# A change to a kernel

A Trainium2 kernel in raw Bass. Each change is traced through the code before it is run; then its result is given, and at the end why.

## The inputs

From the reference program:

~~~python
kernel_name = 'mk_gnn_resnorm_d4_gnn_r32_c24c62'
~~~

The reference program's inputs, by name, type and shape:

~~~text
x: float32 [50000, 128]
src: int32 [25000]
dst: int32 [25000]
edge_weight1: float32 [25000, 1]
node_vec: float32 [50000]
L0_gnn_W: float32 [128, 128]
L0_gnn_att: float32 [1, 8, 32]
L1_gnn_fc11_w: float32 [128, 128]
L1_gnn_fc11_b: float32 [128]
L1_gnn_fc12_w: float32 [128, 128]
L1_gnn_fc12_b: float32 [128]
L1_gnn_fc13_w: float32 [128, 128]
L1_gnn_fc13_b: float32 [128]
L1_gnn_conv1_w: float32 [128, 128]
L1_gnn_conv1_b: float32 [128]
L1_gnn_fc21_w: float32 [128, 128]
L1_gnn_fc21_b: float32 [128]
L1_gnn_fc22_w: float32 [128, 128]
L1_gnn_fc22_b: float32 [128]
L1_gnn_fc23_w: float32 [128, 128]
L1_gnn_fc23_b: float32 [128]
L1_gnn_conv2_w: float32 [128, 128]
L1_gnn_conv2_b: float32 [128]
L2_gnn_Wq: float32 [128, 128]
L2_gnn_Wk: float32 [128, 128]
L2_gnn_Wv: float32 [128, 128]
L2_gnn_Wo: float32 [128, 128]
L2_gnn_bo: float32 [128]
L2_gnn_Wf1: float32 [128, 512]
L2_gnn_bf1: float32 [512]
L2_gnn_Wf2: float32 [512, 128]
L2_gnn_bf2: float32 [128]
L2_gnn_g1: float32 [128]
L2_gnn_b1: float32 [128]
L2_gnn_g2: float32 [128]
L2_gnn_b2: float32 [128]
L3_gnn_Ws0: float32 [128, 128]
L3_gnn_Wn0: float32 [128, 128]
L3_gnn_b0: float32 [128]
L3_gnn_Ws1: float32 [128, 128]
L3_gnn_Wn1: float32 [128, 128]
L3_gnn_b1: float32 [128]
L3_gnn_Ws2: float32 [128, 128]
L3_gnn_Wn2: float32 [128, 128]
L3_gnn_b2: float32 [128]
~~~

## The kernel

This version passes the check below. Parts that the changes do not touch are left out, as marked.

~~~python
from contextlib import ExitStack, contextmanager
import concourse.bass as bass
from concourse import mybir
ALU = mybir.AluOpType
ACT = mybir.ActivationFunctionType
F32 = mybir.dt.float32
F16 = mybir.dt.float16
I32 = mybir.dt.int32
P = 128
D = 128
N = 50000
E = 25000
TB = 4
BLK = TB * P
NODE_BLOCKS = -(-N // BLK)
NPAD = NODE_BLOCKS * BLK
# ... lines 17 to 43 left out
def run_blocks(eng, blocks, body, unroll=2):
    first = 4
    for b in range(first):
        body(b, b % unroll, b // unroll)
    rounds = (blocks - first) // unroll
    with eng.Fori(0, rounds) as i:
        for s in range(unroll):
            body(i * unroll + (first + s), s, i + first // unroll)
    for b in range(first + rounds * unroll, blocks):
        body(b, b % unroll, b // unroll)
def back(lag, b, s, turn, unroll=4):
    return b - lag, (s - lag) % unroll, turn - 1 if s < lag else turn
def later(b, lag=2):
    return not isinstance(b, int) or b >= lag
def block_rows(table, b):
    return table[bass.ds(b * BLK, BLK), :].rearrange("(p j) c -> p j c", j=TB)
def as_row(v):
    return v.rearrange("(a c) -> a c", a=1)
def setup(nc, k, x, src, dst, edge_w, node_vec, w):
    R = len(k.vec_names)
    with phase(nc, "setup") as (sb, ps, sem):
# ... lines 65 to 139 left out
        def _(pool):
# ... lines 141 to 150 left out
            def gather_nv(b, s, turn):
                pool.wait_ge(staged, b + 1)
                pool.nop(nofuse=True)
# ... lines 154 to 156 left out
            run_blocks(pool, EDGE_BLOCKS, gather_nv)
# ... lines 158 to 181 left out
        def _(dve):
# ... lines 183 to 219 left out
            for i, (a, b) in enumerate((("fc11_b", "conv1_b"), ("fc21_b", "conv2_b"))):
                a, b = k.vec_names.index(a), k.vec_names.index(b)
                dve.tensor_tensor(k.bsum[:, i:i + 1], k.vec[:, a:a + 1], k.vec[:, b:b + 1], ALU.add).then_inc(sums, 1)
# ... lines 223 to 238 left out
            run_blocks(dve, EDGE_BLOCKS, keep)
# ... lines 240 to 243 left out
def sort_edges(nc, k, which):
    pay, key_dram, out = k.payload[which], k.key_dram[which], k.sorted_dram[which]
    with phase(nc, f"sort{which}") as (sb, ps, sem):
# ... lines 247 to 265 left out
        total = ps("total", [P, 512])
# ... lines 267 to 278 left out
        def _(sp):
# ... lines 280 to 283 left out
            run_blocks(sp, EDGE_BLOCKS, load_rows)
# ... lines 285 to 290 left out
        def _(dve):
# ... lines 292 to 303 left out
            run_blocks(dve, EDGE_BLOCKS, count)
            dve.wait_ge(counted, TILES)
            dve.tensor_copy(counts[:, :], total[:, 0:NCOL]).then_inc(step, 1)
# ... lines 307 to 309 left out
            dve.tensor_tensor_scan(col_sum[:, 1:NCOL + 1], k.ones[:, 0:NCOL], sums[:, 0, 0:NCOL], 0.0, ALU.mult, ALU.add).then_inc(step, 1)
            dve.wait_ge(step, 3)
            dve.tensor_tensor(start[:, :], sums[:, 1, 0:NCOL], col_sum[:, 0:NCOL], ALU.add).then_inc(step, 1)
            def stage(b, s):
                dve.tensor_copy(key_now[:, s, :], pay[:, bass.ds(b * TB, TB), 0]).then_inc(keys_staged, 1)
            def place_block(b, s, turn):
# ... lines 316 to 336 left out
                dve.scalar_tensor_tensor(place[:, s, :], found[:, s, :], 1.0, rank[:, s, :], ALU.add, ALU.add).then_inc(cargo_ready, 1)
                dve.tensor_copy(cargo[:, s, :, :], pay[:, bass.ds(b * TB, TB), :]).then_inc(cargo_ready, 1)
            run_blocks(dve, EDGE_BLOCKS, place_block)
        @block.tensor
        def _(pe):
            def count(b, s, turn):
                for j in range(TB):
                    pe.wait_ge(onehots, b * (2 * TB) + 2 * (j + 1))
                    pe.matmul(total[:, 0:NCOL], oh_part[:, s, j, :], oh_col[:, s, j, :],
                              start=isinstance(b, int) and b == 0 and j == 0, stop=False, skip_group_check=True).then_inc(counted, 1)
            run_blocks(pe, EDGE_BLOCKS, count)
# ... lines 348 to 351 left out
            pe.matmul(total[:, 0:NCOL], k.ident[:, :], start[:, :], start=True, stop=False, skip_group_check=True).then_inc(added, 1)
            def place_block(b, s, turn):
                for j in range(TB):
# ... lines 355 to 359 left out
                    pe.matmul(total[:, 0:NCOL], oh_part[:, s, j, :], oh_col[:, s, j, :], start=False, stop=False,
# ... lines 361 to 365 left out
            run_blocks(pe, EDGE_BLOCKS, place_block)
        @block.scalar
        def _(act):
            def keep(b, s, turn):
                for j in range(TB):
# ... lines 371 to 373 left out
                    act.copy(base[:, j % 2, :], total[:, 0:NCOL]).then_inc(base_ready, 1)
                    act.wait_ge(turned_ok, b * TB + (j + 1))
                    act.copy(oh_turned[:, j % 2, :], turned[:, j % 2, 0:P]).then_inc(turned_kept, 1)
            run_blocks(act, EDGE_BLOCKS, keep)
        @block.gpsimd
        def _(pool):
            def send(b, s, turn):
                pool.wait_ge(cargo_ready, b * 2 + 2)
                pool.nop(nofuse=True)
# ... lines 383 to 385 left out
            run_blocks(pool, EDGE_BLOCKS, send)
# ... lines 387 to 389 left out
def sorted_lists(nc, k, which):
    table = k.sorted_dram[which]
    with phase(nc, f"lists{which}") as (sb, ps, sem):
# ... lines 393 to 404 left out
        def _(sp):
            for i in range(3):
                first = (1, 0, 2)[i]
                sp.dma_start(words[:, i, :, :, :].rearrange("t h p w -> t h (p w)"),
                             table[first:first + EPAD, :].rearrange("(h t p) w -> t h (p w)", h=2, p=P)).then_inc(loaded, 16)
# ... lines 410 to 418 left out
        def _(dve):
# ... lines 420 to 431 left out
            dve.tensor_tensor(idx[:, 2], diff[:, :, :], spare[:, :, :], ALU.add).then_inc(step, 1)
# ... lines 433 to 455 left out
def scatter_add_rows(pool, target, rows, index, done):
    for j in range(TB):
        pool.indirect_dma_start(out=target, out_offset=bass.IndirectOffsetOnAxis(ap=index[:, j:j + 1], axis=0),
                                in_=rows[:, j * D:(j + 1) * D], in_offset=None, bounds_check=ROWS - 1, oob_is_err=True,
                                compute_op=ALU.add).then_inc(done, 16)
def edge_pool_program(pool, gathers, end_index, target, y, stage, sems):
    index_ready, rows_used, rows_in, y_ready, sent = sems
    END = len(gathers)
    def gather(b, s, count):
        if later(b):
            pool.wait_ge(rows_used, b - 1)
        for i, (_, index, _) in enumerate(gathers):
# ... lines 468 to 470 left out
        pool.nop(nofuse=True)
        for i, (source, _, rows) in enumerate(gathers):
            gather_rows(pool, source, rows[:, s, :], stage[:, s, i, :], rows_in[s])
    def scatter(b, s, turn, count):
# ... lines 475 to 479 left out
        pool.nop(nofuse=True)
        scatter_add_rows(pool, target, y[:, s, :], stage[:, s, END, :], sent[s])
# ... lines 482 to 489 left out
    with pool.Fori(0, pairs) as i:
# ... lines 491 to 500 left out
def attend_layer0(nc, k, x):
    target = k.table[0]
    with phase(nc, "layer0") as (sb, ps, sem):
# ... lines 504 to 517 left out
        inv_done, out_done, turned_out = sem("inv_done"), sem("out_done"), sem("turned_out")
# ... lines 519 to 521 left out
        def _(pool):
            edge_pool_program(pool, [(x, k.at_key[0], xs_rows), (x, k.at_other[0], xd_rows)], k.at_end[0], target, y, stage,
                              (index_ready, rows_used, rows_in, y_ready, sent))
        @block.sync
        def _(sp):
            def load(b, s, turn):
# ... lines 528 to 532 left out
            run_blocks(sp, EDGE_BLOCKS, load)
        @block.tensor
        def _(pe):
# ... lines 536 to 551 left out
            def turn_out(b, s):
# ... lines 553 to 557 left out
                ins.then_inc(turned_out, 1)
# ... lines 559 to 562 left out
            run_blocks(pe, EDGE_BLOCKS, both)
            turn_out(EDGE_BLOCKS - 1, (EDGE_BLOCKS - 1) % 2)
        @block.scalar
        def _(act):
            def keep_y(b, s, turn):
                act.wait_ge(turned_out, b + 1)
# ... lines 569 to 571 left out
            def body(b, s, turn):
# ... lines 573 to 581 left out
                if later(b, 1):
                    keep_y(b - 1, 1 - s, turn if s else turn - 1)
            run_blocks(act, EDGE_BLOCKS, body)
            keep_y(EDGE_BLOCKS - 1, (EDGE_BLOCKS - 1) % 2, (EDGE_BLOCKS - 1) // 2)
        @block.vector
        def _(dve):
            def body(b, s, turn):
# ... lines 589 to 605 left out
                first = isinstance(b, int) and b == 0
                dve.tensor_tensor_scan(asum[:, s, :], same[:, s, :], alpha[:, :], 0.0 if first else asum[:, 1 - s, BLK - 1:BLK],
                                       ALU.mult, ALU.add).then_inc(asum_done, 1)
                dve.wait_ge(msg_done, b + 1)
                dve.tensor_tensor_scan(osum[:, s, :], same[:, s, :], msg[:, :], 0.0 if first else osum[:, 1 - s, BLK - 1:BLK],
                                       ALU.mult, ALU.add).then_inc(osum_done, 1)
# ... lines 612 to 617 left out
                if later(b):
                    dve.wait_ge(turned_out, b - 1)
                dve.scalar_tensor_tensor(out[:, s, :], inv[:, :], 1e-16, osum[:, s, :], ALU.add, ALU.mult).then_inc(out_done, 1)
            run_blocks(dve, EDGE_BLOCKS, body)
        block.__exit__(None, None, None)
def aggregate(nc, k, title, source, target, weight, relu, mean):
    with phase(nc, title) as (sb, ps, sem):
# ... lines 625 to 628 left out
        msg, total = sb("msg", [P, 2, BLK]), sb("total", [P, 2, BLK])
# ... lines 630 to 634 left out
        msg_done, total_done, multiplied = sem("msg_done"), sem("total_done"), sem("multiplied")
        ones_set, count_done, inv_done, avg_done = sem("ones_set"), sem("count_done"), sem("inv_done"), sem("avg_done")
        sums, sums_done = (avg, avg_done) if mean else (total, total_done)
# ... lines 638 to 641 left out
        def _(pool):
            edge_pool_program(pool, [(source, k.at_other[1], rows)], k.at_end[1], target, y, stage,
                              (index_ready, rows_used, rows_in, y_ready, sent))
        @block.sync
        def _(sp):
            def load(b, s, turn):
# ... lines 648 to 653 left out
            run_blocks(sp, EDGE_BLOCKS, load)
        @block.tensor
        def _(pe):
            def body(b, s, turn):
# ... lines 658 to 668 left out
                ins.then_inc(multiplied, 1)
            run_blocks(pe, EDGE_BLOCKS, body)
        @block.scalar
        def _(act):
            def body(b, s, turn):
                act.wait_ge(multiplied, b + 1)
# ... lines 675 to 677 left out
            run_blocks(act, EDGE_BLOCKS, body)
        @block.vector
        def _(dve):
            if mean:
                dve.memset(ones[:, :], 1.0).then_inc(ones_set, 1)
                dve.wait_ge(ones_set, 1)
            def body(b, s, turn):
                first = isinstance(b, int) and b == 0
                dve.wait_ge(rows_used, b + 1)
                dve.wait_ge(lines_in[s], turn * (16 * lines) + 16 * lines)
                if later(b):
                    dve.wait_ge(total_done, b - 1)
                if mean:
                    if relu:
                        dve.tensor_scalar(msg[:, s, :], p_x[:, s, :], 0.0, None, ALU.max).then_inc(msg_done, 1)
                    else:
                        dve.tensor_copy(msg[:, s, :], p_x[:, s, :]).then_inc(msg_done, 1)
                elif relu:
                    dve.scalar_tensor_tensor(msg[:, s, :], p_x[:, s, :], 0.0, wrow[:, s, :], ALU.max, ALU.mult).then_inc(msg_done, 1)
                else:
                    dve.tensor_tensor(msg[:, s, :], p_x[:, s, :], wrow[:, s, :], ALU.mult).then_inc(msg_done, 1)
                if mean:
                    if later(b, 1):
                        dve.wait_ge(inv_done, b)
                        dve.wait_ge(count_done, b)
                    dve.tensor_tensor_scan(count[:, s, :], same[:, s, :], ones[:, :], 0.0 if first else count[:, 1 - s, BLK - 1:BLK],
                                           ALU.mult, ALU.add).then_inc(count_done, 1)
                dve.wait_ge(msg_done, b + 1)
                if later(b, 1):
                    dve.wait_ge(total_done, b)
                if later(b):
                    dve.wait_ge(multiplied, b - 1)
                dve.tensor_tensor_scan(total[:, s, :], same[:, s, :], msg[:, s, :], 0.0 if first else total[:, 1 - s, BLK - 1:BLK],
                                       ALU.mult, ALU.add).then_inc(total_done, 1)
                if mean:
                    dve.wait_ge(count_done, b + 1)
                    if later(b, 1):
                        dve.wait_ge(avg_done, b)
                    dve.reciprocal(inv[:, :], count[:, s, :]).then_inc(inv_done, 1)
                    dve.wait_ge(inv_done, b + 1)
                    dve.wait_ge(total_done, b + 1)
# ... lines 719 to 724 stand in the diff
            return sb(name, [P, 2, BLK])
        xs_rows, xd_rows, xs, xd, same, y, out = (two(n) for n in ("xs_rows", "xd_rows", "xs", "xd", "same", "y", "out"))
        vs, vd, ssum, osum = (two(n) for n in ("vs", "vd", "ssum", "osum"))
        stage = sb("stage", [P, 2, 3, TB], I32)
        def one(name):
            return sb(name, [P, BLK])
        kd, dot1, dot0, self_score, reset, best = (one(n) for n in ("kd", "dot1", "dot0", "self_score", "reset", "best"))
        neg_self, weights, keep_w, pv, gv, vsum, den, inv, norm = (one(n) for n in ("neg_self", "weights", "keep_w", "pv", "gv", "vsum", "den", "inv", "norm"))
        top = sb("top", [P, 2, BLK + 1])
        gap = sb("gap", [P, 3, BLK])
        ex = sb("ex", [P, 3, BLK])
        p_s, p_d, p_qs, p_kd, p_qd, p_vs, p_vd, p_y = (ps(n, [P, 512]) for n in ("p_s", "p_d", "p_qs", "p_kd", "p_qd", "p_vs", "p_vd", "p_y"))
        index_ready, rows_used, y_ready = sem("index_ready"), sem("rows_used"), sem("y_ready")
        rows_in, sent, lines_in = ([sem(f"{n}{s}") for s in range(2)] for n in ("rows_in", "sent", "lines_in"))
        x_ready, qk_done, v_done, kd_ready, v_ready = sem("x_ready"), sem("qk_done"), sem("v_done"), sem("kd_ready"), sem("v_ready")
        dots_done, scored, self_ready = sem("dots_done"), sem("scored"), sem("self_ready")
        den_done, inv_done, norm_done = sem("den_done"), sem("inv_done"), sem("norm_done")
        step, out_done, multiplied, gaps_done, ex_done = sem("step"), sem("out_done"), sem("multiplied"), sem("gaps_done"), sem("ex_done")
        block = nc.Block()
        block.__enter__()
        @block.gpsimd
        def _(pool):
            edge_pool_program(pool, [(source, k.at_other[1], xs_rows), (source, k.at_key[1], xd_rows)], k.at_end[1], target, y, stage,
                              (index_ready, rows_used, rows_in, y_ready, sent))
        @block.sync
        def _(sp):
            def load(b, s, turn):
                if later(b):
                    sp.wait_ge(out_done, b - 1)
                sp.dma_start(same[:, s, :], as_row(k.same_dram[1][bass.ds(b * BLK, BLK)]).to_broadcast([P, BLK])).then_inc(lines_in[s], 16)
            run_blocks(sp, EDGE_BLOCKS, load)
        @block.tensor
        def _(pe):
            def products(b, s, turn):
                pe.wait_ge(rows_in[s], turn * (32 * TB) + 32 * TB)
                if later(b, 1):
                    pe.wait_ge(gaps_done, b)
                for rows, out_ in ((xs_rows, p_s), (xd_rows, p_d)):
# ... lines 763 to 772 left out
                pe.matmul(p_vd[:, :], k.W["Wv"], xd[:, s, :], start=True, stop=True).then_inc(v_done, 1)
# ... lines 774 to 776 left out
            def project(b, s):
# ... lines 778 to 782 left out
                ins.then_inc(multiplied, 1)
# ... lines 784 to 787 left out
            run_blocks(pe, EDGE_BLOCKS, both)
            project(EDGE_BLOCKS - 1, (EDGE_BLOCKS - 1) % 2)
        @block.scalar
        def _(act):
            def keep_y(b, s, turn):
                act.wait_ge(multiplied, b + 1)
# ... lines 794 to 796 left out
            def body(b, s, turn):
                act.wait_ge(rows_used, b + 1)
                if later(b):
                    act.wait_ge(v_done, b - 1)
# ... lines 801 to 806 left out
                act.wait_ge(v_done, b + 1)
# ... lines 808 to 819 left out
                if later(b, 1):
                    keep_y(b - 1, 1 - s, turn if s else turn - 1)
            run_blocks(act, EDGE_BLOCKS, body)
            keep_y(EDGE_BLOCKS - 1, (EDGE_BLOCKS - 1) % 2, (EDGE_BLOCKS - 1) // 2)
        @block.vector
        def _(dve):
# ... lines 826 to 832 left out
            def finish(b, s):
# ... lines 834 to 838 left out
                if later(b):
                    dve.wait_ge(multiplied, b - 1)
                dve.tensor_tensor(out[:, s, :], norm[:, :], vd[:, s, :], ALU.subtract).then_inc(out_done, 1)
            def body(b, s, turn):
                first = isinstance(b, int) and b == 0
# ... lines 844 to 859 left out
                if not first:
# ... lines 861 to 864 left out
                did(dve.tensor_tensor_scan(top[:, s, 1:BLK + 1], reset[:, :], best[:, :], top[:, s, 0:1], ALU.add, ALU.max))
# ... lines 866 to 874 left out
                if not first:
# ... lines 876 to 886 left out
                did(dve.tensor_tensor_scan(ssum[:, s, :], keep_w[:, :], weights[:, :], 0.0 if first else ssum[:, 1 - s, BLK - 1:BLK],
                                           ALU.mult, ALU.add))
                settle()
                did(dve.tensor_tensor_scan(osum[:, s, :], keep_w[:, :], vsum[:, :], 0.0 if first else osum[:, 1 - s, BLK - 1:BLK],
                                           ALU.mult, ALU.add))
                dve.tensor_scalar(den[:, :], ssum[:, s, :], 1e-8, None, ALU.add).then_inc(den_done, 1)
                assert n == STEPS, n
            run_blocks(dve, EDGE_BLOCKS, body)
# ... lines 895 to 898 left out
def node_pass(nc, k, title, a_table, u, b_table=None, store=None, dense=None, residual=None, target=None):
# ... lines 900 to 902 left out
    with phase(nc, title) as (sb, ps, sem):
# ... lines 904 to 907 left out
        ut, gate, prod, ot, yo = (sb(n, [P, 2, BLK]) for n in ("ut", "gate", "prod", "ot", "yo"))
        p_t = ps("p_t", [P, 2, 512])
        p_m = [ps(f"p_m{i}", [P, 512]) for i in range(3 if gated else 1)]
        p_o = ps("p_o", [P, 2, 512])
        a_in, b_in = ([sem(f"{n}{s}") for s in range(4)] for n in ("a_in", "b_in"))
        v_done, stats_done, aggr_done, shift_done, rstd_done, u_done = (sem(n) for n in ("v_done", "stats_done", "aggr_done", "shift_done", "rstd_done", "u_done"))
        u_stored, y_stored = ([sem(f"{n}{s}") for s in range(2)] for n in ("u_stored", "y_stored"))
        turned, ut_ready, multiplied, gate_ready, prod_done, ot_done, turned_out, y_done = (
            sem(n) for n in ("turned", "ut_ready", "multiplied", "gate_ready", "prod_done", "ot_done", "turned_out", "y_done"))
        v = v if u == "norm_sum" else a
        a_used = {"norm": u_done, "norm_sum": v_done, "relu": turned}[u]
        last = NODE_BLOCKS - 1
# ... lines 920 to 924 left out
        def _(sp):
            def load(b, s, turn):
                if later(b, 4):
                    sp.wait_ge(a_used, b - 3)
                sp.dma_start(a[:, s, :].rearrange("p (j c) -> p j c", j=TB), block_rows(a_table, b)).then_inc(a_in[s], 16)
                if b_table is not None:
                    if later(b, 4):
                        sp.wait_ge(y_done if residual is not None else v_done, b - 3)
                    sp.dma_start(bb[:, s, :].rearrange("p (j c) -> p j c", j=TB), block_rows(b_table, b)).then_inc(b_in[s], 16)
            run_blocks(sp, NODE_BLOCKS, load, unroll=4)
        @block.gpsimd
        def _(pool):
            def rstd_of(b, s):
                pool.wait_ge(aggr_done, b * TB + TB)
                if later(b):
                    pool.wait_ge(u_done, b - 1)
                pool.tensor_tensor(shifted[:, s, :], mv[:, s, :, 1], k.eps[:, :], ALU.add).then_inc(shift_done, 1)
                pool.wait_ge(shift_done, b + 1)
                pool.tensor_tensor(rstd[:, s, :], shifted[:, s, :], k.neg_half[:, :], ALU.pow).then_inc(rstd_done, 1)
            def store_block(b, s, table, rows, done):
                if table.shape[0] == N and isinstance(b, int) and b == last:
                    pool.dma_start(table[b * BLK:N, :].rearrange("(p j) c -> p j c", j=TB),
                                   rows[0:full, s, :].rearrange("p (j c) -> p j c", j=TB)).then_inc(done[s], 16)
                else:
                    pool.dma_start(block_rows(table, b), rows[:, s, :].rearrange("p (j c) -> p j c", j=TB)).then_inc(done[s], 16)
            def body(b, s, turn):
                if norm:
                    rstd_of(b, s)
                if store is not None and later(b, 1):
                    pool.wait_ge(u_done, b)
                    pool.nop(nofuse=True)
                    store_block(b - 1, 1 - s, store, xn, u_stored)
                if dense is not None and later(b):
                    pool.wait_ge(y_done, b - 1)
                    pool.nop(nofuse=True)
                    store_block(b - 2, s, target, yo, y_stored)
            run_blocks(pool, last, body)
            if norm:
                rstd_of(last, last % 2)
            if store is not None:
                for b in (last - 1, last):
                    pool.wait_ge(u_done, b + 1)
                    store_block(b, b % 2, store, xn, u_stored)
                for s in range(2):
                    pool.wait_ge(u_stored[s], 16 * len(range(s, NODE_BLOCKS, 2)))
            if dense is not None:
                for b in (last - 2, last - 1, last):
                    pool.wait_ge(y_done, b + 1)
                    store_block(b, b % 2, target, yo, y_stored)
                for s in range(2):
                    pool.wait_ge(y_stored[s], 16 * len(range(s, NODE_BLOCKS, 2)))
        @block.vector
        def _(dve):
            def statistics(b, s, turn):
                h = s % 2
                dve.wait_ge(a_in[s], turn * 16 + 16)
                if u == "norm_sum":
# ... lines 982 to 984 left out
                    dve.scalar_tensor_tensor(v[:, s, :], a[:, s, :], 0.0, bb[:, s, :], ALU.max, ALU.add).then_inc(v_done, 1)
                    dve.wait_ge(v_done, b + 1)
# ... lines 987 to 993 left out
                dve.nop(nofuse=True)
                for j in range(TB):
                    dve.bn_aggr(mv[:, h, j, :], stats[:, h, j, :]).then_inc(aggr_done, 1)
            def normalise(b, s, turn):
                h = s % 2
                dve.wait_ge(rstd_done, b + 1)
                if store is not None and later(b):
                    dve.wait_ge(u_stored[h], turn * 32 + s // 2 * 16)
# ... lines 1002 to 1007 left out
            def combine(b, s, turn):
                h = s % 2
                dve.wait_ge(multiplied, b + 1)
                if later(b):
                    dve.wait_ge(turned_out, b - 1)
                if gated:
                    i = dense[1]
                    dve.wait_ge(gate_ready, b + 1)
                    if later(b):
                        dve.wait_ge(ot_done, b - 1)
                    dve.scalar_tensor_tensor(prod[:, h, :], p_m[2][:, :], k.col_of(f"fc{i}3_b"), gate[:, h, :], ALU.add, ALU.mult).then_inc(prod_done, 1)
                    dve.wait_ge(prod_done, b + 1)
                    dve.scalar_tensor_tensor(ot[:, h, :], p_m[0][:, :], k.bsum[:, i - 1:i], prod[:, h, :], ALU.add, ALU.add).then_inc(ot_done, 1)
                elif dense[3]:
                    dve.scalar_tensor_tensor(ot[:, h, :], p_m[0][:, :], dense[2], ut[:, h, :], ALU.add, ALU.add).then_inc(ot_done, 1)
                else:
                    dve.tensor_scalar(ot[:, h, :], p_m[0][:, :], dense[2], None, ALU.add).then_inc(ot_done, 1)
            def add_residual(b, s, turn):
                h = s % 2
                dve.wait_ge(turned_out, b + 1)
                dve.wait_ge(b_in[s], turn * 16 + 16)
                if later(b):
                    dve.wait_ge(y_stored[h], turn * 32 + s // 2 * 16)
                dve.tensor_tensor(yo[:, h, :], p_o[:, h, :], bb[:, s, :], ALU.add).then_inc(y_done, 1)
            def body(b, s, turn):
                if norm:
                    statistics(b, s, turn)
                    if later(b, 1):
                        normalise(*back(1, b, s, turn))
                if dense is not None and later(b, combine_lag):
                    combine(*back(combine_lag, b, s, turn))
                if residual is not None and later(b):
                    add_residual(*back(2, b, s, turn))
            run_blocks(dve, NODE_BLOCKS, body, unroll=4)
# ... lines 1042 to 1050 left out
        if dense is not None:
            @block.tensor
            def _(pe):
                def turn_in(b, s, turn):
# ... lines 1055 to 1065 left out
                def multiply(b, s):
                    pe.wait_ge(ut_ready, b + 1)
                    if later(b, 1):
                        pe.wait_ge(ot_done, b)
                    if gated:
                        for m in (1, 2, 0):
                            ins = pe.matmul(p_m[m][:, :], k.W[f"fc{dense[1]}{m + 1}"], ut[:, s, :], start=True, stop=True)
                    else:
                        ins = pe.matmul(p_m[0][:, :], dense[1], ut[:, s, :], start=True, stop=True)
                    ins.then_inc(multiplied, 1)
                def turn_out(b, s):
                    pe.wait_ge(ot_done, b + 1)
                    if later(b):
                        pe.wait_ge(y_done, b - 1)
                    for j in range(TB):
                        ins = pe.transpose(p_o[:, s, j * D:(j + 1) * D], ot[:, s, j * P:(j + 1) * P], k.ident[:, :])
                    ins.then_inc(turned_out, 1)
                def body(b, s, turn):
                    turn_in(b, s, turn)
# ... lines 1085 to 1087 left out
                run_blocks(pe, NODE_BLOCKS, body, unroll=4)
                turn_out(last, last % 2)
            @block.scalar
            def _(act):
                def body(b, s, turn):
                    act.wait_ge(turned, b + 1)
                    if later(b):
                        act.wait_ge(multiplied, b - 1)
                        act.wait_ge(ot_done, b - 1)
# ... lines 1097 to 1099 left out
                        act.activation(ut[:, s, :], p_t[:, s, :], ACT.Relu).then_inc(ut_ready, 1)
                    if residual is None and later(b, 1):
                        keep_y(b - 1, 1 - s, turn if s else turn - 1)
                    if gated:
                        act.wait_ge(multiplied, b + 1)
                        if later(b):
                            act.wait_ge(prod_done, b - 1)
                        act.activation(gate[:, s, :], p_m[1][:, :], ACT.Identity, bias=k.col_of(f"fc{dense[1]}2_b")).then_inc(gate_ready, 1)
                def keep_y(b, s, turn):
                    act.wait_ge(turned_out, b + 1)
                    if later(b):
                        act.wait_ge(y_stored[s], turn * 16)
                    act.copy(yo[:, s, :], p_o[:, s, :]).then_inc(y_done, 1)
                run_blocks(act, NODE_BLOCKS, body)
                if residual is None:
                    keep_y(last, last % 2, last // 2)
        block.__exit__(None, None, None)
def ffn_pass(nc, k, sum_table, x_table, store, weight, bias, target):
    with phase(nc, "ffn") as (sb, ps, sem):
        def two(name):
            return sb(name, [P, 2, BLK])
        a, xb = (sb(n, [P, 4, BLK]) for n in ("a", "xb"))
        xn, xt, yt, zn, zg, v, x3, ut, ot, yo = (two(n) for n in ("xn", "xt", "yt", "zn", "zg", "v", "x3", "ut", "ot", "yo"))
        hidden = sb("hidden", [P, 4, BLK])
        xplus = two("xplus")
        g2_block, b2_block = sb("g2_block", [P, BLK]), sb("b2_block", [P, BLK])
        stats = [sb(f"stats{i}", [P, 2, TB, 6]) for i in range(3)]
        mv = [sb(f"mv{i}", [P, 2, TB, 2]) for i in range(3)]
        shifted, rstd = [sb(f"shifted{i}", [P, 2, TB]) for i in range(3)], [sb(f"rstd{i}", [P, 2, TB]) for i in range(3)]
        p_t, p_h, p_f, p_z, p_u = ps("p_t", [P, 512]), ps("p_h", [P, 2, 512]), ps("p_f", [P, 512]), ps("p_z", [P, 2, 512]), ps("p_u", [P, 512])
        p_m = ps("p_m", [P, 512])
        a_in, x_in = ([sem(f"{n}{s}") for s in range(4)] for n in ("a_in", "x_in"))
        u_stored, y_stored = ([sem(f"{n}{s}") for s in range(2)] for n in ("u_stored", "y_stored"))
        stats_done, aggr_done, shift_done, rstd_done = ([sem(f"{n}{i}") for i in range(3)] for n in ("stats_done", "aggr_done", "shift_done", "rstd_done"))
        tiled, xn_done, turned, xt_ready, h_done, gelu_done, f_done, yt_done = (
            sem(n) for n in ("tiled", "xn_done", "turned", "xt_ready", "h_done", "gelu_done", "f_done", "yt_done"))
        z_turned, zn_done, zg_done, xplus_done, v_done, x3_done, u_turned, ut_ready = (
            sem(n) for n in ("z_turned", "zn_done", "zg_done", "xplus_done", "v_done", "x3_done", "u_turned", "ut_ready"))
        multiplied, ot_done, turned_out, y_done = (sem(n) for n in ("multiplied", "ot_done", "turned_out", "y_done"))
# ... lines 1139 to 1158 stand in the diff
                if later(b, 4):
                    sp.wait_ge(xn_done, b - 3)
                sp.dma_start(a[:, s, :].rearrange("p (j c) -> p j c", j=TB), block_rows(sum_table, b)).then_inc(a_in[s], 16)
# ... lines 1162 to 1168 stand in the diff
                def f(b, s, turn):
                    pool.wait_ge(aggr_done[i], b * TB + TB)
                    if later(b):
                        pool.wait_ge(used, b - 1)
                    pool.tensor_tensor(shifted[i][:, s % 2, :], mv[i][:, s % 2, :, 1], k.eps[:, :], ALU.add).then_inc(shift_done[i], 1)
# ... lines 1174 to 1192 stand in the diff
                dve.tensor_copy(g2_block[:, j * D:(j + 1) * D], k.g2[:, :]).then_inc(tiled, 1)
                dve.tensor_copy(b2_block[:, j * D:(j + 1) * D], k.b2[:, :]).then_inc(tiled, 1)
            dve.wait_ge(tiled, 2 * TB)
            def statistics(i, b, s, rows, used):
                if later(b):
                    dve.wait_ge(aggr_done[i], b * TB - TB)
                for j in range(TB):
                    dve.bn_stats(stats[i][:, s % 2, j, :], rows[:, j * D:(j + 1) * D]).then_inc(stats_done[i], 1)
                if later(b):
                    dve.wait_ge(used, b - 1)
                dve.wait_ge(stats_done[i], b * TB + TB)
                dve.nop(nofuse=True)
                for j in range(TB):
                    dve.bn_aggr(mv[i][:, s % 2, j, :], stats[i][:, s % 2, j, :]).then_inc(aggr_done[i], 1)
            def normalise(i, b, s, out_, rows, done):
                dve.wait_ge(rstd_done[i], b + 1)
                for j in range(TB):
                    ins = dve.tensor_scalar(out_[:, j * D:(j + 1) * D], rows[:, j * D:(j + 1) * D], mv[i][:, s % 2, j, 0:1], rstd[i][:, s % 2, j:j + 1],
                                            ALU.subtract, ALU.mult)
                ins.then_inc(done, 1)
            def stage_a1(b, s, turn):
                dve.wait_ge(a_in[s], turn * 16 + 16)
                statistics(0, b, s, a[:, s], xn_done)
            def stage_a2(b, s, turn):
                if later(b):
                    dve.wait_ge(turned, b - 1)
                normalise(0, b, s, xn[:, s % 2], a[:, s], xn_done)
            def stage_a3(b, s, turn):
                dve.wait_ge(f_done, b + 1)
                if later(b):
                    dve.wait_ge(z_turned, b - 1)
                dve.scalar_tensor_tensor(yt[:, s % 2, :], p_f[:, :], k.col_of("bf2"), xt[:, s % 2, :], ALU.add, ALU.add).then_inc(yt_done, 1)
# ... lines 1225 to 1234 stand in the diff
                normalise(1, b, s, zn[:, s % 2], p_z[:, s % 2], zn_done)
                dve.wait_ge(zn_done, b + 1)
                if later(b):
                    dve.wait_ge(v_done, b - 1)
                dve.tensor_tensor(zg[:, s % 2, :], zn[:, s % 2, :], g2_block[:, :], ALU.mult).then_inc(zg_done, 1)
                dve.wait_ge(zg_done, b + 1)
                dve.wait_ge(xplus_done, b + 1)
                if later(b):
                    dve.wait_ge(x3_done, b - 1)
                dve.tensor_tensor(v[:, s % 2, :], zg[:, s % 2, :], xplus[:, s % 2, :], ALU.add).then_inc(v_done, 1)
                dve.wait_ge(v_done, b + 1)
                statistics(2, b, s, v[:, s % 2], x3_done)
            def stage_b3(b, s, turn):
                if later(b):
# ... lines 1249 to 1260 stand in the diff
                pe.wait_ge(xn_done, b + 1)
                if later(b, 1):
                    pe.wait_ge(xt_ready, b)
                for j in range(TB):
                    ins = pe.transpose(p_t[:, j * P:(j + 1) * P], xn[:, s % 2, j * D:(j + 1) * D], k.ident[:, :])
                ins.then_inc(turned, 1)
            def ffn(b, s, turn):
                pe.wait_ge(xt_ready, b + 1)
                for c in range(4):
                    if c >= 2 or later(b, 1):
                        pe.wait_ge(gelu_done, b * 4 + (c - 1))
                    pe.matmul(p_h[:, c % 2, :], k.W["Wf1"][:, c * D:(c + 1) * D], xt[:, s % 2, :], start=True, stop=True).then_inc(h_done, 1)
                    if c >= 1:
                        second(b, c - 1)
                second(b, 3).then_inc(f_done, 1)
            def second(b, c):
                pe.wait_ge(gelu_done, b * 4 + (c + 1))
                if c == 0 and later(b, 1):
                    pe.wait_ge(yt_done, b)
                return pe.matmul(p_f[:, :], k.W["Wf2"][:, c, :], hidden[:, c, :], start=c == 0, stop=c == 3)
            def turn_z(b, s, turn):
                pe.wait_ge(yt_done, b + 1)
                if later(b):
                    pe.wait_ge(zn_done, b - 1)
                for j in range(TB):
                    ins = pe.transpose(p_z[:, s % 2, j * D:(j + 1) * D], yt[:, s % 2, j * P:(j + 1) * P], k.ident[:, :])
# ... lines 1287 to 1294 stand in the diff
            def last_product(b, s, turn):
                pe.wait_ge(ut_ready, b + 1)
                if later(b, 1):
                    pe.wait_ge(ot_done, b)
                pe.matmul(p_m[:, :], weight, ut[:, s % 2, :], start=True, stop=True).then_inc(multiplied, 1)
            def turn_y(b, s, turn):
                pe.wait_ge(ot_done, b + 1)
# ... lines 1302 to 1308 stand in the diff
                act.wait_ge(turned, b + 1)
                if later(b):
                    act.wait_ge(yt_done, b - 1)
                act.activation(xt[:, s % 2, :], p_t[:, :], ACT.Identity, scale=k.col_of("g1"), bias=k.col_of("b1")).then_inc(xt_ready, 1)
            def gelus(b, s, turn):
                for c in range(4):
                    act.wait_ge(h_done, b * 4 + (c + 1))
                    if later(b, 1):
                        act.wait_ge(f_done, b)
                    act.activation(hidden[:, c, :], p_h[:, c % 2, :], ACT.Gelu, bias=k.col_of(f"bf1_{c}")).then_inc(gelu_done, 1)
            def take_u(b, s, turn):
                act.wait_ge(u_turned, b + 1)
                if later(b):
                    act.wait_ge(multiplied, b - 1)
                act.copy(ut[:, s % 2, :], p_u[:, :]).then_inc(ut_ready, 1)
            def keep_y(b, s, turn):
                act.wait_ge(turned_out, b + 1)
# ... lines 1326 to 1332 stand in the diff
def build(nc, a, out):
    k = Kit()
    w = {
        "fc11": a["L1_gnn_fc11_w"], "fc12": a["L1_gnn_fc12_w"], "fc13": a["L1_gnn_fc13_w"], "conv1": a["L1_gnn_conv1_w"],
        "fc21": a["L1_gnn_fc21_w"], "fc22": a["L1_gnn_fc22_w"], "fc23": a["L1_gnn_fc23_w"], "conv2": a["L1_gnn_conv2_w"],
        "Wq": a["L2_gnn_Wq"], "Wk": a["L2_gnn_Wk"], "Wv": a["L2_gnn_Wv"], "Wo": a["L2_gnn_Wo"], "Wf1": a["L2_gnn_Wf1"],
        "Wf2": a["L2_gnn_Wf2"], "W0": a["L0_gnn_W"],
        "Ws0": a["L3_gnn_Ws0"], "Wn0": a["L3_gnn_Wn0"], "Ws1": a["L3_gnn_Ws1"], "Wn1": a["L3_gnn_Wn1"],
        "Ws2": a["L3_gnn_Ws2"], "Wn2": a["L3_gnn_Wn2"], "g2": a["L2_gnn_g2"], "b2": a["L2_gnn_b2"],
        "fc11_b": a["L1_gnn_fc11_b"], "conv1_b": a["L1_gnn_conv1_b"], "fc12_b": a["L1_gnn_fc12_b"], "fc13_b": a["L1_gnn_fc13_b"],
        "fc21_b": a["L1_gnn_fc21_b"], "conv2_b": a["L1_gnn_conv2_b"], "fc22_b": a["L1_gnn_fc22_b"], "fc23_b": a["L1_gnn_fc23_b"],
        "bo": a["L2_gnn_bo"], "bf2": a["L2_gnn_bf2"], "g1": a["L2_gnn_g1"], "b1": a["L2_gnn_b1"],
        "b0_3": a["L3_gnn_b0"], "b1_3": a["L3_gnn_b1"], "b2_3": a["L3_gnn_b2"],
        "attL": a["L0_gnn_att"][:, :, 0:HID], "attR": a["L0_gnn_att"][:, :, HID:2 * HID],
    }
    for c in range(4):
        w[f"bf1_{c}"] = a["L2_gnn_bf1"][c * D:(c + 1) * D]
    k.vec_names = VECTORS
    def dram(name, shape, dt=F32):
        return nc.dram_tensor(name, shape, dt).ap()
    k.key_dram = [dram(f"keys{i}", (EPAD,), I32) for i in range(2)]
    k.oth_dram = [dram(f"others{i}", (EPAD,), I32) for i in range(2)]
    k.w_dram = dram("edge_weights", (EPAD,))
    k.sorted_dram = [dram(f"sorted{i}", (EPAD + 2, 4)) for i in range(2)]
    k.same_dram = [dram(f"same{i}", (EPAD,)) for i in range(2)]
    k.weight_dram = [dram(f"weight{i}", (EPAD,)) for i in range(2)]
    k.nv_dram = [dram(f"nv{i}", (EPAD,)) for i in range(2)]
    k.table = [dram(f"table{i}", (ROWS, D)) for i in range(2)]
    k.x1, k.x2, k.x3 = (dram(n, (NPAD, D)) for n in ("x1", "x2", "x3"))
    with ExitStack() as ctx:
        def sb(name, shape, dt=F32):
            return ctx.enter_context(nc.sbuf_tensor(name, shape, dt))
        k.W = {}
        squares = ["fc11", "fc12", "fc13", "conv1", "fc21", "fc22", "fc23", "conv2", "Wq", "Wk", "Wv", "Wo", "W0T", "Ws0T", "Wn0T",
                   "Ws1T", "Wn1T", "Ws2T", "Wn2T", "WvT", "attLW", "attRW", "Wvo"]
        all_w = sb("all_w", [P, len(squares), D])
        for i, name in enumerate(squares):
            k.W[name] = all_w[:, i, :]
        k.W["Wf1"] = sb("Wf1", [P, 4 * D])[:, :]
# ... lines 1372 to 1376 left out
        k.before, k.above, k.head = sb("before", [P, P]), sb("above", [P, P]), sb("head_mask", [P, P])
# ... lines 1378 to 1390 left out
        first, second = k.table
        col = k.col_of
        attend_layer0(nc, k, a["x"])
        node_pass(nc, k, "own1", first, "norm", store=k.x1, dense=("gated", 1), target=second)
        aggregate(nc, k, "conv1", k.x1, second, k.W["conv1"], relu=False, mean=False)
        node_pass(nc, k, "own2", second, "relu", dense=("gated", 2), target=first)
        aggregate(nc, k, "conv2", second, first, k.W["conv2"], relu=True, mean=False)
        node_pass(nc, k, "value", first, "norm_sum", b_table=k.x1, store=k.x2, dense=("linear", k.W["Wvo"], col("bo"), True), target=second)
        attend_layer2(nc, k, k.x2, second)
        ffn_pass(nc, k, second, k.x2, k.x3, k.W["Ws0T"], col("b0_3"), first)
        aggregate(nc, k, "sage0", k.x3, first, k.W["Wn0T"], relu=False, mean=True)
        node_pass(nc, k, "own4", first, "relu", dense=("linear", k.W["Ws1T"], col("b1_3"), True), target=second)
        aggregate(nc, k, "sage1", first, second, k.W["Wn1T"], relu=True, mean=True)
        node_pass(nc, k, "own5", second, "relu", dense=("linear", k.W["Ws2T"], col("b2_3"), False), residual=k.x3, target=first)
        aggregate(nc, k, "sage2", second, first, k.W["Wn2T"], relu=True, mean=True)
        node_pass(nc, k, "last", first, "norm", store=out)
# ... lines 1407 to 1425 left out
~~~

## The check

Each version is built for the chip and then run in the instruction-level simulator with its race detector on. The run must end, and the outputs must be finite and agree with the reference within bounds. A version can fail by a data race, a semaphore race, a deadlock, NaN or inf, wrong values, a read of memory that it has not written, or a refusal by the build. The simulator fills memory that was never written with NaN and refuses most reads of bytes that still belong to an earlier tile. The race detector takes semaphore waits and drains, with what follows from them, as order. Queue order serves between TensorE's matmuls and transposes, except in the row-tile case below; on another engine it does not order a compute instruction's write after an earlier compute instruction's read, whatever the distance. It also counts as data races, when nothing orders them, two engines on one PSUM bank and 32-partition quadrant, reads included; two matmuls from different row tiles of one tiling mode into one bank and quadrant; and two Pool instructions in which different Q7 cores both read or both write the same 16 partitions, the cores being counted from each operand's start partition. A wait on an engine's compute instruction covers its earlier compute instructions. Most reads of SBUF or PSUM bytes last written under another tensor's name are refused, padding included.

## Change 1, to the kernel above

~~~diff
--- before.py
+++ after.py
@@ -719,6 +719,20 @@
                     dve.tensor_tensor(avg[:, s, :], total[:, s, :], inv[:, :], ALU.mult).then_inc(avg_done, 1)
             run_blocks(dve, EDGE_BLOCKS, body)
         block.__exit__(None, None, None)
+def steps(eng, stages, total=NODE_BLOCKS):
+    first, drain = 8, max(lag for lag, _ in stages)
+    def one(n, s, turn):
+        for lag, f in stages:
+            if not isinstance(n, int) or 0 <= n - lag < total:
+                f(*back(lag, n, s, turn))
+    for n in range(first):
+        one(n, n % 4, n // 4)
+    rounds = (total - first) // 4
+    with eng.Fori(0, rounds) as i:
+        for s in range(4):
+            one(i * 4 + (first + s), s, i + first // 4)
+    for n in range(first + 4 * rounds, total + drain):
+        one(n, n % 4, n // 4)
 def attend_layer2(nc, k, source, target):
     with phase(nc, "layer2") as (sb, ps, sem):
         def two(name):
@@ -1139,20 +1153,6 @@
         last = NODE_BLOCKS - 1
         block = nc.Block()
         block.__enter__()
-        def steps(eng, stages, total=NODE_BLOCKS):
-            def one(b, s, turn):
-                for lag, f in stages:
-                    if not isinstance(b, int) or 0 <= b - lag < total:
-                        f(*back(lag, b, s, turn))
-            first = 4
-            for b in range(first):
-                one(b, b % 4, b // 4)
-            rounds = (total - first) // 4
-            with eng.Fori(0, rounds) as i:
-                for s in range(4):
-                    one(i * 4 + (first + s), s, i + first // 4)
-            for b in range(first + 4 * rounds, total + 2):
-                one(b, b % 4, b // 4)
         @block.sync
         def _(sp):
             def load(b, s, turn):
@@ -1162,7 +1162,17 @@
                 if later(b, 4):
                     sp.wait_ge(xplus_done, b - 3)
                 sp.dma_start(xb[:, s, :].rearrange("p (j c) -> p j c", j=TB), block_rows(x_table, b)).then_inc(x_in[s], 16)
-            run_blocks(sp, NODE_BLOCKS, load, unroll=4)
+            def store_x3(b, s, turn):
+                sp.wait_ge(x3_done, b + 1)
+                sp.dma_start(block_rows(store, b), x3[:, s % 2, :].rearrange("p (j c) -> p j c", j=TB)).then_inc(u_stored[s % 2], 16)
+            def store_y(b, s, turn):
+                sp.wait_ge(y_done, b + 1)
+                sp.dma_start(block_rows(target, b), yo[:, s % 2, :].rearrange("p (j c) -> p j c", j=TB)).then_inc(y_stored[s % 2], 16)
+            steps(sp, [(0, load), (5, store_x3), (7, store_y)])
+            for s in range(2):
+                n = 16 * len(range(s, NODE_BLOCKS, 2))
+                sp.wait_ge(u_stored[s], n)
+                sp.wait_ge(y_stored[s], n)
         @block.gpsimd
         def _(pool):
             def rstd_of(i, used):
@@ -1174,19 +1184,13 @@
                     pool.wait_ge(shift_done[i], b + 1)
                     pool.tensor_tensor(rstd[i][:, s % 2, :], shifted[i][:, s % 2, :], k.neg_half[:, :], ALU.pow).then_inc(rstd_done[i], 1)
                 return f
-            def stores(b, s, turn):
-                pool.wait_ge(x3_done, b + 1)
-                pool.nop(nofuse=True)
-                pool.dma_start(block_rows(store, b), x3[:, s % 2, :].rearrange("p (j c) -> p j c", j=TB)).then_inc(u_stored[s % 2], 16)
-            def store_y(b, s, turn):
-                pool.wait_ge(y_done, b + 1)
-                pool.nop(nofuse=True)
-                pool.dma_start(block_rows(target, b), yo[:, s % 2, :].rearrange("p (j c) -> p j c", j=TB)).then_inc(y_stored[s % 2], 16)
-            steps(pool, [(0, rstd_of(0, xn_done)), (1, rstd_of(1, zn_done)), (1, rstd_of(2, x3_done)), (1, stores), (2, store_y)])
-            for s in range(2):
-                n = 16 * len(range(s, NODE_BLOCKS, 2))
-                pool.wait_ge(u_stored[s], n)
-                pool.wait_ge(y_stored[s], n)
+            def x_plus_b2(b, s, turn):
+                pool.wait_ge(x_in[s], turn * 16 + 16)
+                if later(b):
+                    pool.wait_ge(v_done, b - 1)
+                pool.tensor_tensor(xplus[:, s % 2, :], xb[:, s, :], b2_block[:, :], ALU.add).then_inc(xplus_done, 1)
+            pool.wait_ge(tiled, 2 * TB)
+            steps(pool, [(1, x_plus_b2), (0, rstd_of(0, xn_done)), (2, rstd_of(1, zn_done)), (2, rstd_of(2, x3_done))])
         @block.vector
         def _(dve):
             for j in range(TB):
@@ -1225,10 +1229,6 @@
             def stage_b1(b, s, turn):
                 dve.wait_ge(z_turned, b + 1)
                 statistics(1, b, s, p_z[:, s % 2], zn_done)
-                dve.wait_ge(x_in[s], turn * 16 + 16)
-                if later(b):
-                    dve.wait_ge(v_done, b - 1)
-                dve.tensor_tensor(xplus[:, s % 2, :], xb[:, s, :], b2_block[:, :], ALU.add).then_inc(xplus_done, 1)
             def stage_b2(b, s, turn):
                 if later(b):
                     dve.wait_ge(zg_done, b - 1)
@@ -1249,12 +1249,7 @@
                     dve.wait_ge(u_stored[s % 2], turn * 32 + s // 2 * 16)
                     dve.wait_ge(u_turned, b - 1)
                 normalise(2, b, s, x3[:, s % 2], v[:, s % 2], x3_done)
-            def stage_c(b, s, turn):
-                dve.wait_ge(multiplied, b + 1)
-                if later(b):
-                    dve.wait_ge(turned_out, b - 1)
-                dve.tensor_scalar(ot[:, s % 2, :], p_m[:, :], bias, None, ALU.add).then_inc(ot_done, 1)
-            steps(dve, [(0, stage_a1), (1, stage_b1), (0, stage_a2), (1, stage_b2), (2, stage_c), (0, stage_a3), (1, stage_b3)])
+            steps(dve, [(2, stage_b1), (0, stage_a1), (2, stage_b2), (0, stage_a2), (2, stage_b3), (1, stage_a3)])
         @block.tensor
         def _(pe):
             def turn_in(b, s, turn):
@@ -1287,8 +1282,8 @@
                 ins.then_inc(z_turned, 1)
             def turn_u(b, s, turn):
                 pe.wait_ge(x3_done, b + 1)
-                if later(b, 1):
-                    pe.wait_ge(y_done, b)
+                if later(b):
+                    pe.wait_ge(y_done, b - 1)
                 for j in range(TB):
                     ins = pe.transpose(p_u[:, j * P:(j + 1) * P], x3[:, s % 2, j * D:(j + 1) * D], k.ident[:, :])
                 ins.then_inc(u_turned, 1)
@@ -1299,10 +1294,12 @@
                 pe.matmul(p_m[:, :], weight, ut[:, s % 2, :], start=True, stop=True).then_inc(multiplied, 1)
             def turn_y(b, s, turn):
                 pe.wait_ge(ot_done, b + 1)
+                if later(b, 1):
+                    pe.wait_ge(y_done, b)
                 for j in range(TB):
                     ins = pe.transpose(p_u[:, j * D:(j + 1) * D], ot[:, s % 2, j * P:(j + 1) * P], k.ident[:, :])
                 ins.then_inc(turned_out, 1)
-            steps(pe, [(1, turn_z), (0, turn_in), (2, turn_u), (2, last_product), (0, ffn), (2, turn_y)])
+            steps(pe, [(1, ffn), (0, turn_in), (3, turn_u), (1, turn_z), (3, last_product), (4, turn_y)])
         @block.scalar
         def _(act):
             def take_x(b, s, turn):
@@ -1326,7 +1323,12 @@
                 if later(b):
                     act.wait_ge(y_stored[s % 2], turn * 32 + s // 2 * 16)
                 act.copy(yo[:, s % 2, :], p_u[:, :]).then_inc(y_done, 1)
-            steps(act, [(0, take_x), (2, take_u), (0, gelus), (2, keep_y)])
+            def add_bias(b, s, turn):
+                act.wait_ge(multiplied, b + 1)
+                if later(b):
+                    act.wait_ge(turned_out, b - 1)
+                act.activation(ot[:, s % 2, :], p_m[:, :], ACT.Identity, bias=bias).then_inc(ot_done, 1)
+            steps(act, [(1, gelus), (0, take_x), (3, take_u), (3, add_bias), (4, keep_y)])
         block.__exit__(None, None, None)
 VECTORS = ["fc11_b", "conv1_b", "fc12_b", "fc13_b", "fc21_b", "conv2_b", "fc22_b", "fc23_b", "bo", "bf2", "g1", "b1",
            "b0_3", "b1_3", "b2_3", "bf1_0", "bf1_1", "bf1_2", "bf1_3", "attL", "attR"]
~~~

### Trace

1. Hunks in order.
 - `steps` moves to module level: `first` 8 instead of 4, and the drain is the largest lag instead of 2.
 - SP takes `store_x3` (lag 5) and `store_y` (lag 7) plus the closing waits; touches x3, yo, `u_stored`, `y_stored`.
 - Pool loses the stores and gains `x_plus_b2` (xb, b2_block, xplus, `xplus_done`); its rstd lags become 0, 2, 2.
 - DVE loses the xplus add and `stage_c`; its lags become 2, 0, 2, 0, 2, 1.
 - PE: `turn_u` waits `y_done` for b-1, `turn_y` gains a wait of b; order and lags are new; both write the single bank p_u.
 - ACT gains `add_bias` (p_m to ot, `ot_done`); its lags become 1, 0, 3, 3, 4.

2. Loop bounds. NODE_BLOCKS = ceil(50000/512) = 98. The prologue runs n = 0..7, rounds = 90//4 = 22 cover 8..95, and the tail is range(96, 98 + drain): to 99 on Pool and DVE, 101 on PE and ACT, 104 on SP. The `0 <= n - lag < total` guard trims the static trips. In the Fori n starts at 8, so the smallest block is 1 for `store_y`, 3 for `store_x3` and 4 for `keep_y`; `later` then answers True. Could that be wrong for a block below its lag? `store_y` and `store_x3` call no `later`; `load` has lag 0, so b >= 8. Every other lag is at most 4, so b >= 4. No false wait appears.

3. `back` with large lags. For lag 5 and s = 0 at turn t the block is 4t-5 = 4(t-2)+3, but `back` returns turn t-1. That is a wrong turn. Lag 7 likewise is wrong for s = 0..2. Are those turns used? `store_x3` and `store_y` use only b and `s % 2`, and (s-lag)%4 is right. `keep_y`, at lag 4, does use turn: 4t+s-4 gives turn t-1 with the same s, which is what `back` returns. Its wait `turn * 32 + s // 2 * 16` is 16*(b//2), the stores of that parity through b-2. The wrong turns are dead values.

4. The p_u bank. PE's order is turn_u(b), last_product(b), turn_y(b-1), then turn_u(b+1). Does turn_y(b-1) overwrite p_u before `take_u` of b has read it? `last_product` in front waits `ut_ready` b+1, which `take_u` raises. Does turn_u(b) overwrite unread turn_y(b-2)? It waits `y_done` >= b-1, blocks 0..b-2 copied. First trips: n = 3 turn_u(0); n = 4 turn_u(1), last_product(1) with `ut_ready` >= 2, turn_y(0). Last trips: n = 100 turn_u(97), turn_y(96); n = 101 has no turn_u, and turn_y(97) follows turn_y(96) directly, but `y_done` >= 97 means keep_y(96) has finished. The new wait closes the tail, and ACT's reads never share that bank with a PE write.

5. ot and p_m on ACT. `add_bias` reads p_m after `multiplied` b+1; last_product(b) waits `ot_done` >= b, so the preceding read is over. ot's two slots: `turned_out` >= b-1 before the write of b. `bias` is a per-partition column, the same form as `k.col_of("b1")` given to another ACTIVATE; the Trainium skill allows a [128,1] bias operand and PSUM reads by ScalarE. The arithmetic is unchanged.

6. xplus on Pool. `pool.wait_ge(tiled, 2 * TB)` = 8 covers all eight tile copies of g2_block and b2_block. xb is covered by `x_in[s]` at turn*16+16. The overwritten xplus slot was read by the v add of b-2: `v_done` >= b-1. DVE's reader waits `xplus_done` b+1. SP's reload of xb four blocks later waits `xplus_done` >= b-3. All operands are SBUF, starting at partition 0, so no Q7 core crosses another's partitions. In `x_in`, load b+4 is issued only after xplus of b, so no second DMA is in flight on one semaphore.

7. Stores on SP. `store_x3` waits `x3_done` b+1, raised on the last of the four normalise instructions. DVE's stage_b3 of b+2 waits `u_stored` for b before overwriting, so store b+2 cannot overlap store b on its semaphore; keep_y does the same for `y_stored`. Closing totals: 16*49 = 784 on each, matching 49 blocks per parity. The removed Pool nops belonged to Pool DMAs, while `load` on SP already issues straight after its waits.

8. Rings by lag at a middle step n.
 - DVE b3(n-2) needs store of x3 n-4, which is SP's step n+1, behind load(n+1). That load needs `xn_done` and `xplus_done` >= n-2, blocks n-3, made at DVE step n-3 and Pool step n-2. SP's step n store_y(n-7) needs ACT step n-3. No return to DVE step n.
 - b2(n-2) needs xplus(n-2), Pool step n-1, and rstd1(n-2), which Pool runs after x_plus_b2(n-1) (`v_done` >= n-2, DVE step n-1) and rstd0(n) (DVE a1(n), issued before b2). rstd2 follows b2's statistics and precedes b3.
 - PE ffn(n-1) pairs with ACT gelus(n-1), both first on their queues. turn_in(n) needs DVE a2(n), before which DVE asks PE only for z_turned of n-2, step n-1.
 - a3(n-1) needs ffn(n-1), earlier on PE; turn_z(n-1) needs a3(n-1); take_u(n-3), add_bias(n-3) and keep_y(n-4) follow PE's order turn_u, last_product, turn_y. take_x(n) needs yt of n-2, DVE step n-1.
 - keep_y(n-4) needs store_y(n-6), SP step n+1, which needs y_done of n-6, ACT step n-2, and no ACT event of step n.
 Nothing closes a cycle.

9. Remaining reuse under the longer lags. xt: take_x(b) waits `yt_done` >= b-1, which implies ffn(b-2). p_z: turn_z(b) waits `zn_done` >= b-1, and its two slots are separate banks. p_f: `second` waits `yt_done` >= b at c == 0. p_h: ffn chunk 0 waits `gelu_done` >= 4b-1, the previous chunk 2. mv and rstd: `used` >= b-1, the normalise of b-2. x3: `u_turned` >= b-1 and the store. Two-slot depth is enforced by waits, not by lag.

10. Weighing. No buffer, bank or semaphore is added. The riskiest new access is turn_y(97) into p_u with no turn_u between; `pe.wait_ge(y_done, b)` closes it. The wrong turn from `back` reaches no wait. The forecast is that the version ends with correct values.

Verdict before the run: it passes the check (chance of passing: 90 in 100).

### Result

The version passed the check.

## Why change 1 passed

A near version failed with a data race:

~~~text
PsumBankConflict: PSUM bank conflict (core 0): Activation READ(ffn_p_u) and the earlier PE WRITE(ffn_p_u) both use PSUM bank 6, partitions 0-31, and nothing orders them: the earlier instruction is PE instruction #9546 and engine Activation is only synchronized with PE instructions through #9542.
Prior Instruction I-10663 :  PE Matmult out=[dt.float32@ffn_p_u_set+384:[[512, 128], [1, 128]]] in=[dt.float32@ident_set:[[128, 128], [1, 128]], dt.float32@ffn_ot_set+896:[[1024, 128], [1, 128]]] start_tensor_calc=True stop_tensor_calc=True is_transpose=True tile_size=(128, 128) tile_position=(0, 0)  update:S[ffn_turned_out]++1
[cut]
~~~

From that version to this one:

~~~diff
--- before.py
+++ after.py
@@ -1295,4 +1295,6 @@
             def turn_y(b, s, turn):
                 pe.wait_ge(ot_done, b + 1)
+                if later(b, 1):
+                    pe.wait_ge(y_done, b)
                 for j in range(TB):
                     ins = pe.transpose(p_u[:, j * D:(j + 1) * D], ot[:, s % 2, j * P:(j + 1) * P], k.ident[:, :])
~~~

The place most easily broken is the single bank `p_u`, which both `turn_u` and `turn_y` write and which ACT reads in `take_u` and `keep_y`. PE runs `(3, turn_u)`, `(3, last_product)`, `(4, turn_y)`. While `turn_u` still has blocks, `last_product` of block b waits `ut_ready` for b + 1, and ACT raises that in `take_u`, so `turn_y` of b-1 finds `p_u` read.

In the drain, at n = 101, only `turn_y(97)` remains. It comes straight after `turn_y(96)`, and `pe.wait_ge(ot_done, b + 1)` does not say that `keep_y(96)` has copied `p_u`. The added `pe.wait_ge(y_done, b)`, here 97, says it.

The near version lacks exactly those two lines. Its message has an Activation read of `ffn_p_u` against PE transpose #9546, whose input is `ffn_ot_set` and which updates `ffn_turned_out`, so it is `turn_y`; ACT was synchronized only through #9542, four PE instructions earlier. That fits the last of the four transposes of `turn_y(97)` running beside `keep_y(96)`; the block numbers are likely, since the message prints none. The rule, in the message and on the Trainium skill's PSUM page: two engines may not use one bank and quadrant unordered.

On a chip. No chip run of this version is shown, and a pass in the simulator leaves that open.

The trace in hindsight. The forecast was right. Step 4 decided it: it ran the tail, found that n = 101 has no `turn_u`, and closed `turn_y(97)` with `y_done` >= 97; step 10 named the same access as the riskiest. Recounted: 98 blocks, 22 rounds covering 8..95, tails to 99, 101 and 104, closing total 784, all as stated.

Step 8's "asks PE only for z_turned" passes over `dve.wait_ge(turned, b - 1)` at the head of `stage_a2`, which asks for an older block of `turn_in` and closes no ring. The pass settles the ring of waits in step 8 for the simulator. Steps 7 and 9 rest on printed lines: every line of `ffn_pass` stands in the listing or in the diff.

To carry over. When stages sharing one PSUM bank are re-lagged, run the drain trips by hand: a stage that ordered the bank's reuse in the steady state may have ended, and the remaining writer then needs some other wait that covers the reader.
